# A change to a kernel

A Trainium2 kernel in raw Bass. Each change is traced through the code before it is run; then its result is given, and at the end why.

## The reference

~~~python
import numpy as np
import jax
import jax.numpy as jnp
def _softmax(x, axis=-1):
    return jax.nn.softmax(x, axis=axis)
def _gelu(x):
    return jax.nn.gelu(x, approximate=True)
def _silu(x):
    return jax.nn.silu(x)
def _sigmoid(x):
    return jax.nn.sigmoid(x)
def _layernorm(x, axis=-1, eps=1e-05):
    m = jnp.mean(x, axis=axis, keepdims=True)
    v = jnp.var(x, axis=axis, keepdims=True)
    return (x - m) / jnp.sqrt(v + eps)
def _scatter_add(tgt, idx, src, axis=0):
    return tgt.at[idx].add(src)
def _segment_sum(src, seg, n):
    return jax.ops.segment_sum(src, seg, n)
kernel_name = 'mk_adj_resnorm_d1_adj_r2_64b2d9'
def setup_inputs(seed: int=0):
    np.random.seed(seed)
    _w = jnp.asarray
    def _rec_inputs():
        import jax
        import jax.numpy as jnp
        _gk = jax.random.key(seed)
        x = -0.0002928 + 1 * jax.random.normal(jax.random.fold_in(_gk, 1), (8192, 256), jnp.float32)
        _a = jax.random.bernoulli(jax.random.fold_in(_gk, 2), 0.000244141, (8192, 8192))
        _a = jnp.logical_or(_a, jnp.eye(8192, dtype=bool))
        _af = _a.astype(jnp.float32)
        _af = _af * jax.random.uniform(jax.random.fold_in(_gk, 3), (8192, 8192), jnp.float32, 0.05, 1)
        adj = _af
        return (x, adj)
    x, adj = _rec_inputs()
    def _L0_gnn_setup():
        import jax, jax.numpy as jnp
        import numpy as np
        def _bin_sign(v):
            return jnp.sign(v)
        def _bin_sign_z(v):
            return jnp.maximum(jnp.sign(v), 0.0)
        key = jax.random.key(seed)
        k1, k2, k3 = jax.random.split(key, 3)
        N, D_IN, D_OUT = (4096, 256, 256)
        x = jax.random.normal(k1, (N, D_IN), dtype=jnp.float32)
        support = jax.random.uniform(k2, (N, N), dtype=jnp.float32)
        weight = jax.random.normal(k3, (D_OUT, D_IN), dtype=jnp.float32)
        return {'x': x, 'support': support, 'weight': weight}
    _L0_gnn_all = _L0_gnn_setup()
    _L0_gnn_in = {k: v for k, v in _L0_gnn_all.items() if k in ('weight',)}
    del _L0_gnn_all
    return {'x': x, 'adj': adj, 'L0_gnn_weight': _L0_gnn_in['weight']}
def reference(x, adj, L0_gnn_weight):
    import jax
    import jax.numpy as jnp
    def _L0_gnn_ref(x, support, weight):
        import jax, jax.numpy as jnp
        import numpy as np
        def _bin_sign(v):
            return jnp.sign(v)
        def _bin_sign_z(v):
            return jnp.maximum(jnp.sign(v), 0.0)
        bw = _bin_sign(weight)
        ba = _bin_sign_z(x)
        xw = ba @ bw.T
        out = support @ xw
        return jax.nn.relu(out)
    x = _layernorm(x + _L0_gnn_ref(x, adj, L0_gnn_weight), axis=-1)
    return x
_drawn_inputs = setup_inputs
def setup_inputs(seed=0):
    import zlib
    import numpy as np
    out = dict(_drawn_inputs(seed))
    spreads = {}
    factors = {}
    for name, (base, spread) in spreads.items():
        noise = np.random.default_rng([zlib.crc32(name.encode()), seed]).standard_normal(out[name].shape)
        drawn = base * np.exp(spread * noise) if base else spread * noise
        out[name] = jnp.asarray(drawn.astype(out[name].dtype))
    for name, factor in factors.items():
        out[name] = (out[name] * factor).astype(out[name].dtype)
    return out
~~~

## The kernel

This version passes the check below.

~~~python
import concourse.bass as bass
from concourse import mybir
from contextlib import ExitStack
P = 128
Q = 32
G = P // Q
BANK = 512
def build(nc, x, adj, w, out):
    f32, f32r, bf16 = mybir.dt.float32, mybir.dt.float32r, mybir.dt.bfloat16
    ALU = mybir.AluOpType
    ACT = mybir.ActivationFunctionType
    N, D = x.shape
    MB = BANK
    NT = MB // Q
    MT = MB // P
    NBLK = N // MB
    DH = D // P
    SLOTS = 4
    CH = 8
    KC = N // CH
    KG = KC // G
    KB = KG // Q
    NCHUNK = NBLK * CH
    UK = 2
    UE = UK * MB
    UPC = KB // UK
    UB = CH * UPC
    UNITS = NBLK * UB
    RING = 6
    V_UNITS = 10
    TP = 4
    EPS = 1e-5
    GK = 4
    GROUPS = CH * KB // GK
    UPG = GK // UK
    STEP_BUFS = 2
    EARLY_CASTS = 3
    C4 = D // G
    MEANS_AT, VARS_AT = 8, 16
    TAIL = 4
    HALF = MB // 2
    PIECES = [(NBLK - 1, range(0, MT // 2))] + [(NBLK + i, range(m, m + 1)) for i, m in enumerate(range(MT // 2, MT))]
    kinds = ["V" if n * V_UNITS % UB < V_UNITS else "P" for n in range(UB)] * NBLK
    kinds[1] = "V"
    kinds[UPC * 3:UPC * 3 + 2] = "VP"
    before = {k: [0] * (UNITS + 1) for k in "PV"}
    for n, kind in enumerate(kinds):
        for k in "PV":
            before[k][n + 1] = before[k][n] + (k == kind)
    assert "VV" not in "".join(kinds[1:]) and kinds[-1] == "P"
    def ordinal(n):
        return before[kinds[n]][n]
    HALVED = 3
    UPFRONT = 4
    X_PIECES = [(g * GK, GK) for g in range(HALVED * UPC // UPG)] + [(c * KB, KB) for c in range(HALVED, CH)]
    def piece_of_group(g):
        return [i for i, (first, count) in enumerate(X_PIECES) if first <= g * GK < first + count][0]
    def piece_of_chunk(c):
        return X_PIECES.index((c * KB, KB))
    adj_v = adj.rearrange("(b t i) (c g k) -> b c g i t k", t=NT, i=Q, c=CH, g=G)
    x_turn = x.rearrange("(c g b j) d -> c g j b d", c=CH, g=G, b=KB)
    x_quads = x.rearrange("(b t r) (q c) -> b q r t c", t=NT, r=Q, q=G)
    out_quads = out.rearrange("(b t r) (q c) -> b q r t c", t=NT, r=Q, q=G)
    x_rows = x.rearrange("(b m p) d -> b p m d", m=MT, p=P)
    out_rows = out.rearrange("(b m p) d -> b p m d", m=MT, p=P)
    w_rows = w.rearrange("(a p) i -> p a i", p=P)
    ctx = ExitStack()
    with ctx:
        def sb(name, shape, dt):
            return ctx.enter_context(nc.sbuf_tensor(name, shape, dt))
        def sem(name):
            return ctx.enter_context(nc.semaphore(name))
        with nc.sbuf_tensor("x_sb", [P, CH * KB, D], f32) as x_sb:
            pass
        xw = sb("xw", [P, CH * KB, D], f32r)
        raw = sb("raw", [P, SLOTS, NT * KG], f32)
        turned = sb("turned", [P, TP, UE], f32)
        hi = sb("hi", [P, RING, UE], f32r)
        lo = sb("lo", [P, RING, UE], f32r)
        rows = sb("rows", [P, MT, D], f32)
        rows_e = sb("rows_e", [P, NT, C4], f32)
        relu = sb("relu", [P, DH, MB], f32)
        ident = sb("ident", [P, P], f32)
        ident_b = sb("ident_b", [P, P], bf16)
        stats = sb("stats", [P, MT, 6], f32)
        mv = sb("mv", [P, MT, 2], f32)
        std = sb("std", [P, MT], f32)
        rstd = sb("rstd", [P, MT], f32)
        shift = sb("shift", [P, MT], f32)
        quad = sb("quad", [P, Q], f32)
        quads = sb("quads", [P, P], f32)
        stats_q = sb("stats_q", [P, NT, 6], f32)
        dev_q = sb("dev_q", [P, NT, 2], f32)
        sq_q = sb("sq_q", [P, NT, 2], f32)
        std_q = sb("std_q", [P, NT], f32)
        rstd_q = sb("rstd_q", [P, NT], f32)
        shift_q = sb("shift_q", [P, NT], f32)
        eps = sb("eps", [P, 1], f32)
        warm = sb("warm", [P, 1], f32)
        rows_q = [rows_e[:], rows[:].rearrange("p m d -> p (m d)").rearrange("p (t c) -> p t c", t=NT)]
        flat = [t.rearrange("p a b -> p (a b)") for t in (relu[:], rows[:])]
        cast_x = flat[0].bitcast(bf16).rearrange("p (s k d) -> p s k d", s=STEP_BUFS, k=GK)
        step_xT = flat[1].bitcast(bf16).rearrange("p (s k a n) -> p s k a n", s=2, k=GK, a=DH)
        w_sb, w_neg = (flat[1][:, i * DH * D:(i + 1) * DH * D].rearrange("p (a i) -> p a i", a=DH) for i in range(2))
        sign_w = rows_e[:].rearrange("p t c -> p (t c)").bitcast(bf16)[:, 0:DH * D].rearrange("p (a i) -> p a i", a=DH)
        sign_wT = sb("sign_wT", [P, DH, D], bf16)
        ps = ctx.enter_context(nc.psum_tensor("ps", [P, 8 * BANK], f32))
        acc = [[ps[:, (2 * h + a) * BANK:(2 * h + a + 1) * BANK] for a in range(DH)] for h in range(2)]
        pair = [ps[:, 2 * h * BANK:(2 * h + 2) * BANK].rearrange("p (a t r) -> p a t r", a=DH, t=NT) for h in range(2)]
        sum_means, sum_vars = (ps[:, b * BANK:b * BANK + NT] for b in (6, 7))
        back = ps[:, 6 * BANK:8 * BANK].rearrange("p (m d) -> p m d", m=MT)
        turned_v = ps[:, 4 * BANK:6 * BANK]
        tail = [[ps[:, b * BANK:b * BANK + HALF] for b in banks] for banks in ((0, 1), (4, 5))]
        ps_xw = ps[:, 2 * BANK:4 * BANK].rearrange("p (k d) -> p k d", k=GK)
        ps_xT = [ps[:, b * BANK:(b + 1) * BANK].bitcast(bf16).rearrange("p (k a n) -> p k a n", k=GK, a=DH)
                 for b in (6, 7)]
        ps_wT = ps[:, 4 * BANK:5 * BANK].bitcast(bf16)[:, 0:DH * D].rearrange("p (a d) -> p a d", a=DH)
        w_loaded = sem("w_loaded")
        x_loaded = [sem(f"x_loaded{i}") for i in range(len(X_PIECES))]
        halves_loaded = [sem(f"halves_loaded{i}") for i in range(2 * HALVED)]
        adj_loaded = [sem(f"adj_loaded{s}") for s in range(SLOTS)]
        quads_loaded = [sem(f"quads_loaded{i}") for i in range(2)]
        quads_stored = [sem(f"quads_stored{i}") for i in range(2)]
        rows_loaded = sem("rows_loaded")
        rows_stored = sem("rows_stored")
        zeroed = sem("zeroed")
        eps_set = sem("eps_set")
        idents_made = sem("idents_made")
        w_negs = sem("w_negs")
        signs_made = sem("signs_made")
        signs_turned = sem("signs_turned")
        signs_copied = sem("signs_copied")
        first_cast = sem("first_cast")
        pool_casts = sem("pool_casts")
        casts_made = sem("casts_made")
        casts_turned = sem("casts_turned")
        steps_made = sem("steps_made")
        xw_made = sem("xw_made")
        xw_copied = sem("xw_copied")
        units_turned = sem("units_turned")
        his_made = sem("his_made")
        p_los_made = sem("p_los_made")
        v_los_made = sem("v_los_made")
        units_used = sem("units_used")
        tail_sums = sem("tail_sums")
        mains_copied = sem("mains_copied")
        sums_joined = sem("sums_joined")
        sums_turned = sem("sums_turned")
        quad_made = sem("quad_made")
        quads_made = sem("quads_made")
        means_summed = sem("means_summed")
        devs_made = sem("devs_made")
        squares_made = sem("squares_made")
        parts_made = sem("parts_made")
        vars_summed = sem("vars_summed")
        relus_turned = sem("relus_turned")
        sums_made = sem("sums_made")
        stats_made = sem("stats_made")
        mvs_made = sem("mvs_made")
        stds_made = sem("stds_made")
        rstds_made = sem("rstds_made")
        shifts_made = sem("shifts_made")
        blocks_done = sem("blocks_done")
        tile_done = sem("tile_done")
        tile_stored = sem("tile_stored")
        last_piece_done = sem("last_piece_done")
        block = ctx.enter_context(nc.Block())
        LOWER, UPPER = range(0, G // 2), range(G // 2, G)
        def raw_view(ch):
            return raw[:, ch % SLOTS, :].rearrange("p (t k) -> p t k", t=NT)
        def start_chunk(eng, ch, quadrants):
            for g in quadrants:
                eng.dma_start(raw_view(ch)[g * Q:(g + 1) * Q],
                              adj_v[ch // CH, ch % CH, g]).then_inc(adj_loaded[ch % SLOTS], 16)
        def start_half(eng, i, quadrants):
            ch, t0 = i // 2, i % 2 * NT // 2
            for g in quadrants:
                eng.dma_start(raw_view(ch)[g * Q:(g + 1) * Q, t0:t0 + NT // 2],
                              adj_v[0, ch, g, :, t0:t0 + NT // 2]).then_inc(halves_loaded[i], 16)
        def start_x(eng, i, quadrants):
            first, count = X_PIECES[i]
            c, k = first // KB, first % KB
            for g in quadrants:
                eng.dma_start(x_sb[g * Q:(g + 1) * Q, first:first + count],
                              x_turn[c, g, :, k:k + count]).then_inc(x_loaded[i], 16)
        def issue_at(ch, half):
            if ch == 3:
                return 6 + half
            early = 4 + 2 * half if ch < CH else max(CH + 3 - ch, 0) + half
            return UPC * (ch - SLOTS + 1) + early
        def x_at(c, half):
            return {3: 4 + half, 4: 8}.get(c, UPC * c - 9)
        def start_upfront(eng, side):
            for i in range(1, UPFRONT):
                start_x(eng, i, side)
                if i < UPFRONT - 1:
                    start_half(eng, i, side)
        def start_rest_of_halved(eng, n, side):
            if n == 0:
                start_half(eng, 3, side)
            if n == 1:
                start_x(eng, 4, side)
            if n == 2:
                start_half(eng, 4, side)
            if n == 3:
                start_x(eng, 5, side)
                start_half(eng, 5, side[0:1])
            if n == 4:
                start_half(eng, 5, side[1:2])
        def load_quads(eng, b, side):
            if b >= 2:
                eng.wait_ge(quads_stored[b % 2], b // 2 * G * 16)
            elif b == 0:
                eng.wait_ge(signs_turned, 1)
            else:
                eng.wait_ge(xw_made, GROUPS)
            for q in side:
                eng.dma_start(rows_q[b % 2][q * Q:(q + 1) * Q], x_quads[b, q]).then_inc(quads_loaded[b % 2], 16)
        def store_quads(eng, b, side):
            eng.wait_ge(blocks_done, b + 1)
            for q in side:
                eng.dma_start(out_quads[b, q], rows_q[b % 2][q * Q:(q + 1) * Q]).then_inc(quads_stored[b % 2], 16)
        @block.sync
        def _(sp):
            sp.dma_start(w_sb[:, 0], w_rows[:, 0]).then_inc(w_loaded, 16)
            start_x(sp, 0, LOWER)
            start_half(sp, 0, LOWER)
            start_upfront(sp, LOWER)
            for n in range(UPC + 1):
                sp.wait_ge(units_turned, n + 1)
                start_rest_of_halved(sp, n, LOWER)
            def load_chunk(ch):
                if ch >= SLOTS:
                    sp.wait_ge(units_turned, (ch - SLOTS + 1) * UPC)
                start_chunk(sp, ch, LOWER)
            for c in range(HALVED, CH):
                for half in range(2):
                    sp.wait_ge(units_turned, x_at(c, half) + 1)
                    start_x(sp, piece_of_chunk(c), LOWER[half:half + 1])
                for half in range(2):
                    sp.wait_ge(units_turned, issue_at(c, half) + 1)
                    start_chunk(sp, c, LOWER[half:half + 1])
            for b in range(1, NBLK):
                for c in range(CH):
                    load_chunk(b * CH + c)
                    if c == 0:
                        load_quads(sp, b - 1, LOWER)
                    if c == 3 and b >= 2:
                        store_quads(sp, b - 2, LOWER)
            sp.wait_ge(quads_stored[1], (NBLK - 1) // 2 * G * 16)
            sp.dma_start(rows[:], x_rows[NBLK - 1]).then_inc(rows_loaded, 16)
            store_quads(sp, NBLK - 2, LOWER)
            for b, ms in PIECES[0], PIECES[2]:
                if b == NBLK - 1:
                    sp.wait_ge(blocks_done, NBLK)
                else:
                    sp.wait_ge(last_piece_done, 1)
                sp.dma_start(out_rows[NBLK - 1, :, ms[0]:ms[-1] + 1],
                             rows[:, ms[0]:ms[-1] + 1]).then_inc(rows_stored, 16)
            sp.wait_ge(rows_stored, 2 * 16)
            for i in range(2):
                sp.wait_ge(quads_stored[i], (NBLK - i) // 2 * G * 16)
            sp.wait_ge(tile_stored, 16)
        @block.gpsimd
        def _(pool):
            pool.memset(eps[:], EPS).then_inc(eps_set, 1)
            pool.memset(ident[:], 0.0).then_inc(zeroed, 1)
            pool.memset(ident_b[:], 0.0).then_inc(zeroed, 1)
            pool.wait_ge(zeroed, 2)
            for m in (ident, ident_b):
                pool.affine_select(out=m[:], in_=m[:], compare_op=ALU.not_equal, fill=1.0, base=0,
                                   pattern=[[-1, P]], channel_multiplier=1).then_inc(idents_made, 1)
            for g in range(1, EARLY_CASTS):
                pool.wait_ge(x_loaded[g], G * 16)
                if g >= STEP_BUFS:
                    pool.wait_ge(casts_turned, g - STEP_BUFS + 1)
                pool.tensor_copy(cast_x[:, g % STEP_BUFS], x_sb[:, g * GK:(g + 1) * GK]).then_inc(pool_casts, 1)
            for n in range(UNITS):
                if kinds[n] == "P":
                    pool.wait_ge(his_made, n + 1)
                    pool.tensor_tensor(lo[:, n % RING], turned[:, ordinal(n) % TP], hi[:, n % RING].bitcast(f32),
                                       ALU.subtract).then_inc(p_los_made, 1)
        @block.scalar
        def _(act):
            def cast(n):
                act.wait_ge(x_loaded[piece_of_group(n)], G * 16)
                act.wait_ge(casts_turned, n - STEP_BUFS + 1)
                act.activation(cast_x[:, n % STEP_BUFS], x_sb[:, n * GK:(n + 1) * GK],
                               ACT.Copy).then_inc(casts_made, 1)
            def copy_xw(n):
                act.wait_ge(xw_made, n + 1)
                act.activation(xw[:, n * GK:(n + 1) * GK], ps_xw, ACT.Copy).then_inc(xw_copied, 1)
            def make_hi(n):
                act.wait_ge(units_turned, n + 1)
                if n >= RING:
                    act.wait_ge(units_used, n - RING + 1)
                src = turned[:, ordinal(n) % TP] if kinds[n] == "P" else turned_v
                act.activation(hi[:, n % RING], src, ACT.Copy).then_inc(his_made, 1)
            def make_std(n, ms):
                act.wait_ge(mvs_made, n - NBLK + 2)
                act.activation(std[:, ms], mv[:, ms, 1], ACT.Sqrt, bias=eps[:]).then_inc(stds_made, 1)
            def normalise(n, m, last):
                act.wait_ge(shifts_made, n + 1)
                done = act.activation(rows[:, m], rows[:, m], ACT.Identity,
                                      bias=shift[:, m:m + 1], scale=rstd[:, m:m + 1])
                if last:
                    done.then_inc(blocks_done, 1)
            def ending(b, u):
                if u == 23:
                    act.wait_ge(vars_summed, b + 1)
                    act.activation(std_q[:], sum_vars, ACT.Sqrt, bias=eps[:], scale=1.0 / Q).then_inc(stds_made, 1)
                if 27 <= u < 31:
                    act.wait_ge(shifts_made, b + 1)
                    for t in range((u - 27) * G, (u - 26) * G):
                        row = rows_q[b % 2][:, t]
                        done = act.activation(row, row, ACT.Identity, bias=shift_q[:, t:t + 1], scale=rstd_q[:, t:t + 1])
                    if u == 30:
                        done.then_inc(blocks_done, 1)
                if u == 31:
                    store_quads(act, b, UPPER)
            act.dma_start(w_sb[:, 1], w_rows[:, 1]).then_inc(w_loaded, 16)
            start_x(act, 0, UPPER)
            start_half(act, 0, UPPER)
            act.wait_ge(eps_set, 1)
            act.activation(warm[:], eps[:], ACT.Copy)
            start_upfront(act, UPPER)
            for n in range(UNITS):
                make_hi(n)
                if n == UPC:
                    cast(EARLY_CASTS)
                if n < HALVED * UPC and n % UPC in ((0, UPG) if n < UPC else (0,)):
                    copy_xw(n // UPG)
                if UPC <= n < HALVED * UPC and n % UPC == UPC - 1:
                    copy_xw(n // UPG)
                start_rest_of_halved(act, n, UPPER)
                for c in range(HALVED, CH):
                    for half in range(2):
                        if n == x_at(c, half):
                            start_x(act, piece_of_chunk(c), UPPER[half:half + 1])
                for ch in range(HALVED, NCHUNK):
                    for half in range(2):
                        if n == issue_at(ch, half):
                            start_chunk(act, ch, UPPER[half:half + 1])
                if HALVED * UPC <= n < UB and n % UPG:
                    copy_xw(n // UPG)
                if n < UB and n % UPG and EARLY_CASTS < n // UPG + 2 < GROUPS:
                    cast(n // UPG + 2)
                if n % UB == 20 and n // UB < NBLK - 1:
                    load_quads(act, n // UB, UPPER)
                if n >= UB:
                    ending(n // UB - 1, n % UB)
            act.wait_ge(sums_made, NBLK - 1)
            act.wait_ge(units_used, UNITS - TAIL)
            for a in range(DH):
                act.activation(relu[:, a], acc[(NBLK - 1) % 2][a], ACT.Copy).then_inc(mains_copied, 1)
            n, ms = PIECES[0]
            make_std(n, slice(ms[0], ms[-1] + 1))
            for m in ms:
                normalise(n, m, m == ms[-1])
            for n, ms in PIECES[1:]:
                make_std(n, slice(ms[0], ms[-1] + 1))
            n, ms = PIECES[1]
            m = ms[0]
            act.wait_ge(shifts_made, n + 1)
            act.activation(rows[:, m], rows[:, m], ACT.Identity,
                           bias=shift[:, m:m + 1], scale=rstd[:, m:m + 1]).then_inc(tile_done, 1)
            act.wait_ge(tile_done, 1)
            act.dma_start(out_rows[NBLK - 1, :, m:m + 1], rows[:, m:m + 1]).then_inc(tile_stored, 16)
        @block.vector
        def _(dve):
            dve.wait_ge(w_loaded, DH * 16)
            dve.tensor_scalar(w_neg, w_sb, 0.0, None, ALU.is_lt).then_inc(w_negs, 1)
            dve.wait_ge(w_negs, 1)
            dve.scalar_tensor_tensor(out=sign_w, in0=w_sb, scalar=0.0, in1=w_neg,
                                     op0=ALU.is_gt, op1=ALU.subtract).then_inc(signs_made, 1)
            def make_step(n):
                dve.wait_ge(casts_turned, n + 1)
                if n >= 2:
                    dve.wait_ge(xw_made, n - 1)
                dve.tensor_scalar(step_xT[:, n % 2], ps_xT[n % 2], 0.0, None, ALU.is_gt).then_inc(steps_made, 1)
            def turn(n):
                ch, u = n // UPC, n % UPC
                if ch < HALVED:
                    if u < 2:
                        dve.wait_ge(halves_loaded[2 * ch + u], G * 16)
                elif u == 0:
                    dve.wait_ge(adj_loaded[ch % SLOTS], (ch // SLOTS + (ch % SLOTS >= HALVED)) * G * 16)
                if kinds[n] == "P":
                    dst = turned[:, ordinal(n) % TP]
                    if ordinal(n) >= TP:
                        dve.wait_ge(p_los_made, ordinal(n) - TP + 1)
                else:
                    dst = turned_v
                    if n == 0:
                        dve.wait_ge(signs_copied, 1)
                    else:
                        dve.wait_ge(v_los_made, ordinal(n))
                src = raw[:, ch % SLOTS, :].rearrange("p (t k j) -> p k t j", t=NT, j=Q)
                if ch < HALVED:
                    g, t0 = u // UPG, u % UPG * NT // 2
                    uk, src = GK, src[:, g * GK:(g + 1) * GK, t0:t0 + NT // 2]
                else:
                    uk, src = UK, src[:, u * UK:(u + 1) * UK]
                dve.transpose(dst.rearrange("p (k t j) -> p k t j", k=uk, j=Q), src).then_inc(units_turned, 1)
            def make_lo(n):
                dve.wait_ge(his_made, n + 1)
                dve.tensor_tensor(lo[:, n % RING], turned_v[:, :],
                                  hi[:, n % RING].bitcast(f32), ALU.subtract).then_inc(v_los_made, 1)
            def add_rows(ms):
                dve.tensor_tensor(rows[:, ms], back[:, ms], rows[:, ms], ALU.add).then_inc(sums_made, 1)
            def make_stats(n, m):
                dve.wait_ge(sums_made, n + 1)
                dve.bn_stats(stats[:, m], rows[:, m]).then_inc(stats_made, 1)
            def make_mv(m):
                return dve.bn_aggr(mv[:, m], stats[:, m])
            def make_rstd(n, ms):
                dve.wait_ge(stds_made, n + 1)
                dve.reciprocal(rstd[:, ms], std[:, ms]).then_inc(rstds_made, 1)
            def make_shift(n, ms):
                dve.wait_ge(rstds_made, n + 1)
                dve.scalar_tensor_tensor(out=shift[:, ms], in0=mv[:, ms, 0], scalar=-1.0, in1=rstd[:, ms],
                                         op0=ALU.mult, op1=ALU.mult).then_inc(shifts_made, 1)
            def ending(b, u):
                means, parts = stats_q[:, :, 1::3], stats_q[:, :, 2::3]
                back_q = flat[0].rearrange("p (t c) -> p t c", t=NT)
                if u == 7:
                    dve.wait_ge(units_used, (b + 1) * UB)
                    dve.wait_ge(sums_made, b)
                    dve.transpose(flat[0].rearrange("p (t a j) -> p a t j", t=NT, a=DH), pair[b % 2]).then_inc(sums_turned, 1)
                if u == 8:
                    dve.wait_ge(sums_turned, b + 1)
                    dve.wait_ge(quads_loaded[b % 2], (b // 2 + 1) * G * 16)
                    dve.scalar_tensor_tensor(out=rows_q[b % 2], in0=back_q, scalar=0.0, in1=rows_q[b % 2],
                                             op0=ALU.max, op1=ALU.add).then_inc(sums_made, 1)
                if 9 <= u < 13:
                    dve.wait_ge(sums_made, b + 1)
                    for t in range((u - 9) * G, (u - 8) * G):
                        dve.bn_stats(stats_q[:, t], rows_q[b % 2][:, t]).then_inc(stats_made, 1)
                if u == 16:
                    dve.wait_ge(means_summed, b + 1)
                    for e in range(2):
                        last = dve.tensor_tensor(dev_q[:, :, e], stats_q[:, :, 1 + 3 * e], sum_means, ALU.subtract)
                    last.then_inc(devs_made, 1)
                if u == 17:
                    dve.wait_ge(devs_made, b + 1)
                    dve.tensor_tensor(sq_q[:], dev_q[:], dev_q[:], ALU.mult).then_inc(squares_made, 1)
                if u == 18:
                    dve.wait_ge(squares_made, b + 1)
                    dve.scalar_tensor_tensor(out=dev_q[:], in0=sq_q[:], scalar=float(Q), in1=parts,
                                             op0=ALU.mult, op1=ALU.add).then_inc(parts_made, 1)
                if u == 25:
                    dve.wait_ge(stds_made, b + 1)
                    dve.reciprocal(rstd_q[:], std_q[:]).then_inc(rstds_made, 1)
                if u == 26:
                    dve.wait_ge(rstds_made, b + 1)
                    dve.scalar_tensor_tensor(out=shift_q[:], in0=sum_means, scalar=-1.0, in1=rstd_q[:],
                                             op0=ALU.mult, op1=ALU.mult).then_inc(shifts_made, 1)
            def make_quads():
                dve.wait_ge(idents_made, 2)
                dve.tensor_reduce(quad[:], ident[:].rearrange("p (q r) -> p r q", q=G), mybir.AxisListType.X,
                                  ALU.add).then_inc(quad_made, 1)
                dve.wait_ge(quad_made, 1)
                for q in range(G):
                    last = dve.tensor_scalar(quads[:, q * Q:(q + 1) * Q], quad[:], 1.0 / (G * 2), None, ALU.mult)
                last.then_inc(quads_made, 1)
            dve.wait_ge(x_loaded[0], G * 16)
            dve.tensor_copy(cast_x[:, 0], x_sb[:, 0:GK]).then_inc(first_cast, 1)
            dve.wait_ge(signs_turned, 1)
            for i in range(DH):
                last = dve.tensor_copy(sign_wT[:, i].rearrange("p (a q j) -> p a q j", a=DH, q=G),
                                       ps_wT[:, i].rearrange("p (q a j) -> p a q j", q=G, a=DH))
            last.then_inc(signs_copied, 1)
            make_step(0)
            turn(0)
            for n in range(1, UNITS):
                rows_later = n < HALVED * UPC and n % UPC == 1
                if rows_later and kinds[n - 1] == "V":
                    make_lo(n - 1)
                if n == 1:
                    make_step(1)
                turn(n)
                if kinds[n - 1] == "V" and not rows_later and not (n < UB and n % UPC == 0):
                    make_lo(n - 1)
                g = n // UPG
                if n < UB and n % UPG == 0 and g % 2 and g > 1:
                    make_step(g)
                if n < UB and n % UPC == UPC - 1:
                    if kinds[n] == "V":
                        make_lo(n)
                    if g + 1 < GROUPS:
                        make_step(g + 1)
                if n == UB - 2:
                    make_quads()
                if n >= UB:
                    ending(n // UB - 1, n % UB)
            dve.wait_ge(rows_loaded, 16)
            def count(n, ms):
                for m in ms:
                    make_stats(n, m)
                dve.wait_ge(stats_made, (NBLK - 1) * NT + ms[-1] + 1)
                for m in ms:
                    last = make_mv(m)
                last.then_inc(mvs_made, 1)
            def join(i, a):
                half = slice(i * HALF, (i + 1) * HALF)
                dve.wait_ge(mains_copied, a + 1)
                dve.wait_ge(tail_sums, i * DH + a + 1)
                dve.tensor_tensor(relu[:, a, half], tail[i][a], relu[:, a, half], ALU.add).then_inc(sums_joined, 1)
            def add_piece(n, ms):
                dve.wait_ge(relus_turned, (ms[-1] // 2 + 1) * 2)
                piece = slice(ms[0], ms[-1] + 1)
                dve.scalar_tensor_tensor(out=rows[:, piece], in0=back[:, piece], scalar=0.0, in1=rows[:, piece],
                                         op0=ALU.max, op1=ALU.add).then_inc(sums_made, 1)
                count(n, ms)
            join(0, 0)
            join(0, 1)
            n, ms = PIECES[0]
            add_piece(n, ms)
            join(1, 0)
            join(1, 1)
            make_rstd(n, slice(ms[0], ms[-1] + 1))
            make_shift(n, slice(ms[0], ms[-1] + 1))
            for n, ms in PIECES[1:]:
                add_piece(n, ms)
            n, ms = PIECES[1]
            make_rstd(n, slice(ms[0], ms[-1] + 1))
            make_shift(n, slice(ms[0], ms[-1] + 1))
            n, ms = PIECES[2]
            make_rstd(n, slice(ms[0], ms[-1] + 1))
            dve.wait_ge(rstds_made, n + 1)
            m = ms[0]
            dve.tensor_scalar(rows[:, m], rows[:, m], mv[:, m, 0:1], rstd[:, m:m + 1],
                              ALU.subtract, ALU.mult).then_inc(last_piece_done, 1)
        @block.tensor
        def _(pe):
            pe.wait_ge(idents_made, 2)
            pe.wait_ge(signs_made, 1)
            for a in range(DH):
                for i in range(DH):
                    last = pe.transpose(ps_wT[:, i, a * P:(a + 1) * P], sign_w[:, a, i * P:(i + 1) * P], ident_b[:])
            last.then_inc(signs_turned, 1)
            def turn_step(n):
                if n == 0:
                    pe.wait_ge(first_cast, 1)
                elif n < EARLY_CASTS:
                    pe.wait_ge(pool_casts, n)
                else:
                    pe.wait_ge(casts_made, n - EARLY_CASTS + 1)
                if n >= 2:
                    pe.wait_ge(steps_made, n - 1)
                for k in range(GK):
                    for i in range(DH):
                        last = pe.transpose(ps_xT[n % 2][:, k, i], cast_x[:, n % STEP_BUFS, k, i * P:(i + 1) * P],
                                            ident_b[:])
                last.then_inc(casts_turned, 1)
            def make_xw(n):
                pe.wait_ge(steps_made, n + 1)
                if n >= 1:
                    pe.wait_ge(xw_copied, n)
                for k in range(GK):
                    for i in range(DH):
                        last = pe.matmul(ps_xw[:, k], step_xT[:, n % 2, k, i], sign_wT[:, i],
                                         start=(i == 0), stop=(i == DH - 1))
                last.then_inc(xw_made, 1)
            def use_unit(n):
                b, u = n // UB, n % UB
                if b == 0 and u % UPG == 0:
                    pe.wait_ge(xw_copied, u // UPG + 1)
                if u == 0 and b >= 2:
                    pe.wait_ge(sums_turned, b - 1)
                pe.wait_ge(p_los_made if kinds[n] == "P" else v_los_made, ordinal(n) + 1)
                last_step = CH * KB - 1 - (TAIL * UK if b == NBLK - 1 else 0)
                def half_product(k, a, part):
                    step, n0 = u // UPG * GK + k, u % UPG * MB // 2
                    return pe.matmul(acc[b % 2][a][:, n0:n0 + MB // 2], xw[:, step, a * P:(a + 1) * P],
                                     part[:, n % RING, k * MB // 2:(k + 1) * MB // 2],
                                     start=(n == 0 and k == 0 and part is hi), stop=False)
                def product(k, a, part):
                    step = u * UK + k
                    return pe.matmul(acc[b % 2][a], xw[:, step, a * P:(a + 1) * P],
                                     part[:, n % RING, k * MB:(k + 1) * MB],
                                     start=(step == 0 and part is hi),
                                     stop=(step == last_step and part is lo))
                if n < HALVED * UPC:
                    for k in range(GK):
                        for a in range(DH):
                            for part in (hi, lo):
                                last = half_product(k, a, part)
                else:
                    for k in range(UK):
                        for a in range(DH):
                            for part in (hi, lo):
                                last = product(k, a, part)
                last.then_inc(units_used, 1)
            def use_tail():
                for i in range(2):
                    n0 = i * HALF
                    for n in range(UNITS - TAIL, UNITS):
                        if i == 0:
                            pe.wait_ge(p_los_made if kinds[n] == "P" else v_los_made, ordinal(n) + 1)
                        if i == 1 and n == UNITS - TAIL:
                            pe.wait_ge(v_los_made, ordinal(UNITS - 3) + 1)
                        def product(k, a, part):
                            step = n % UB * UK + k
                            return pe.matmul(tail[i][a], xw[:, step, a * P:(a + 1) * P],
                                             part[:, n % RING, k * MB + n0:k * MB + n0 + HALF],
                                             start=(n == UNITS - TAIL and k == 0 and part is hi),
                                             stop=(step == CH * KB - 1 and part is lo))
                        if n < UNITS - 1:
                            for k in range(UK):
                                for a in range(DH):
                                    for part in (hi, lo):
                                        product(k, a, part)
                        else:
                            for a in range(DH):
                                for k in range(UK):
                                    for part in (hi, lo):
                                        last = product(k, a, part)
                                last.then_inc(tail_sums, 1)
                        if i == 1 and n == UNITS - TAIL:
                            turn_piece(0)
                turn_piece(1)
            def turn_piece(i):
                for a in range(DH):
                    pe.wait_ge(sums_joined, i * DH + a + 1)
                    for m in range(i * MT // 2, (i + 1) * MT // 2):
                        last = pe.transpose(back[:, m].rearrange("p (q a j) -> p a q j", q=G, a=DH)[:, a],
                                            relu[:, a, m * P:(m + 1) * P], ident[:])
                        if a == DH - 1:
                            last.then_inc(relus_turned, 1)
            def add_means(b):
                if b == 0:
                    pe.wait_ge(quads_made, 1)
                pe.wait_ge(stats_made, (b + 1) * NT)
                if b:
                    pe.wait_ge(shifts_made, b)
                for e in range(2):
                    last = pe.matmul(sum_means, quads[:], stats_q[:, :, 1 + 3 * e], start=(e == 0), stop=(e == 1))
                last.then_inc(means_summed, 1)
            def add_vars(b):
                pe.wait_ge(parts_made, b + 1)
                if b:
                    pe.wait_ge(stds_made, b)
                for e in range(2):
                    last = pe.matmul(sum_vars, quads[:], dev_q[:, :, e], start=(e == 0), stop=(e == 1))
                last.then_inc(vars_summed, 1)
            turn_step(0)
            pe.wait_ge(signs_copied, 1)
            make_xw(0)
            turn_step(1)
            for n in range(UNITS - TAIL):
                use_unit(n)
                if n < UB and n % UPG == 0:
                    g = n // UPG
                    if g + 1 < GROUPS:
                        make_xw(g + 1)
                    if g + 2 < GROUPS:
                        turn_step(g + 2)
                if n >= UB and n % UB == MEANS_AT:
                    add_means(n // UB - 1)
                if n >= UB and n % UB == VARS_AT:
                    add_vars(n // UB - 1)
            pe.wait_ge(sums_turned, NBLK - 1)
            pe.wait_ge(shifts_made, NBLK - 1)
            use_tail()
_INS = ['x', 'adj', 'L0_gnn_weight']
_OUTS = [((8192, 256), 'float32')]
def kernel(**inputs):
    import numpy as _np
    import concourse.bacc as _bacc
    from concourse import mybir as _mybir
    from concourse.bass_utils import run_bass_kernel_spmd as _run
    nc = _bacc.Bacc("TRN2", target_bir_lowering=False, num_devices=1)
    arrays, args = {}, []
    for name in _INS:
        a = _np.ascontiguousarray(inputs[name])
        arrays[f"in_{name}_dram"] = a
        args.append(nc.dram_tensor(f"in_{name}_dram", a.shape, _mybir.dt.from_np(a.dtype), kind="ExternalInput").ap())
    for i, (shape, dtype) in enumerate(_OUTS):
        dt = _mybir.dt.from_np(_np.dtype(dtype))
        args.append(nc.dram_tensor(f"out_{i}_dram", shape, dt, kind="ExternalOutput").ap())
    build(nc, *args)
    r = _run(nc, [arrays], core_ids=[0])
    got = tuple(r.results[0][f"out_{i}_dram"] for i in range(len(_OUTS)))
    return got[0]
~~~

## The check

Each version is built for the chip and then run in the instruction-level simulator with its race detector on. The run must end, and the outputs must be finite and agree with the reference within bounds. A version can fail by a data race, a semaphore race, a deadlock, NaN or inf, wrong values, a read of memory that it has not written, or a refusal by the build. The simulator fills memory that was never written with NaN and refuses most reads of bytes that still belong to an earlier tile.

## Change 1, to the kernel above

~~~diff
--- before.py
+++ after.py
@@ -36,7 +36,6 @@
     STEP_BUFS = 2
     EARLY_CASTS = 3
     C4 = D // G
-    MEANS_AT, VARS_AT = 8, 16
     TAIL = 4
     HALF = MB // 2
     PIECES = [(NBLK - 1, range(0, MT // 2))] + [(NBLK + i, range(m, m + 1)) for i, m in enumerate(range(MT // 2, MT))]
@@ -87,16 +86,15 @@
         std = sb("std", [P, MT], f32)
         rstd = sb("rstd", [P, MT], f32)
         shift = sb("shift", [P, MT], f32)
-        quad = sb("quad", [P, Q], f32)
-        quads = sb("quads", [P, P], f32)
         stats_q = sb("stats_q", [P, NT, 6], f32)
-        dev_q = sb("dev_q", [P, NT, 2], f32)
-        sq_q = sb("sq_q", [P, NT, 2], f32)
-        std_q = sb("std_q", [P, NT], f32)
-        rstd_q = sb("rstd_q", [P, NT], f32)
-        shift_q = sb("shift_q", [P, NT], f32)
+        scale_q = sb("scale_q", [P, 2, NT], f32)
         eps = sb("eps", [P, 1], f32)
         warm = sb("warm", [P, 1], f32)
+        in0 = relu.rearrange("p a b -> p (a b)")[0:Q]
+        near = in0[:, 0:NT * G * 6].rearrange("p (t q s) -> p t q s", t=NT, q=G)
+        mv_q = in0[:, 384:384 + NT * 2].rearrange("p (t e) -> p t e", t=NT)
+        std_q, neg_q = in0[:, 416:416 + NT], in0[:, 432:432 + NT]
+        fin_q = in0[:, 448:448 + NT * 2].rearrange("p (e t) -> p e t", e=2)
         rows_q = [rows_e[:], rows[:].rearrange("p m d -> p (m d)").rearrange("p (t c) -> p t c", t=NT)]
         flat = [t.rearrange("p a b -> p (a b)") for t in (relu[:], rows[:])]
         cast_x = flat[0].bitcast(bf16).rearrange("p (s k d) -> p s k d", s=STEP_BUFS, k=GK)
@@ -107,7 +105,6 @@
         ps = ctx.enter_context(nc.psum_tensor("ps", [P, 8 * BANK], f32))
         acc = [[ps[:, (2 * h + a) * BANK:(2 * h + a + 1) * BANK] for a in range(DH)] for h in range(2)]
         pair = [ps[:, 2 * h * BANK:(2 * h + 2) * BANK].rearrange("p (a t r) -> p a t r", a=DH, t=NT) for h in range(2)]
-        sum_means, sum_vars = (ps[:, b * BANK:b * BANK + NT] for b in (6, 7))
         back = ps[:, 6 * BANK:8 * BANK].rearrange("p (m d) -> p m d", m=MT)
         turned_v = ps[:, 4 * BANK:6 * BANK]
         tail = [[ps[:, b * BANK:b * BANK + HALF] for b in banks] for banks in ((0, 1), (4, 5))]
@@ -146,13 +143,12 @@
         mains_copied = sem("mains_copied")
         sums_joined = sem("sums_joined")
         sums_turned = sem("sums_turned")
-        quad_made = sem("quad_made")
-        quads_made = sem("quads_made")
-        means_summed = sem("means_summed")
-        devs_made = sem("devs_made")
-        squares_made = sem("squares_made")
-        parts_made = sem("parts_made")
-        vars_summed = sem("vars_summed")
+        relus_made = sem("relus_made")
+        stats_near = sem("stats_near")
+        mvs_near = sem("mvs_near")
+        negs_made = sem("negs_made")
+        fins_made = sem("fins_made")
+        fins_spread = sem("fins_spread")
         relus_turned = sem("relus_turned")
         sums_made = sem("sums_made")
         stats_made = sem("stats_made")
@@ -207,18 +203,18 @@
                 start_half(eng, 5, side[0:1])
             if n == 4:
                 start_half(eng, 5, side[1:2])
-        def load_quads(eng, b, side):
+        def load_quads(eng, b):
             if b >= 2:
                 eng.wait_ge(quads_stored[b % 2], b // 2 * G * 16)
             elif b == 0:
                 eng.wait_ge(signs_turned, 1)
             else:
                 eng.wait_ge(xw_made, GROUPS)
-            for q in side:
+            for q in range(G):
                 eng.dma_start(rows_q[b % 2][q * Q:(q + 1) * Q], x_quads[b, q]).then_inc(quads_loaded[b % 2], 16)
-        def store_quads(eng, b, side):
+        def store_quads(eng, b):
             eng.wait_ge(blocks_done, b + 1)
-            for q in side:
+            for q in range(G):
                 eng.dma_start(out_quads[b, q], rows_q[b % 2][q * Q:(q + 1) * Q]).then_inc(quads_stored[b % 2], 16)
         @block.sync
         def _(sp):
@@ -244,12 +240,12 @@
                 for c in range(CH):
                     load_chunk(b * CH + c)
                     if c == 0:
-                        load_quads(sp, b - 1, LOWER)
+                        load_quads(sp, b - 1)
                     if c == 3 and b >= 2:
-                        store_quads(sp, b - 2, LOWER)
+                        store_quads(sp, b - 2)
             sp.wait_ge(quads_stored[1], (NBLK - 1) // 2 * G * 16)
             sp.dma_start(rows[:], x_rows[NBLK - 1]).then_inc(rows_loaded, 16)
-            store_quads(sp, NBLK - 2, LOWER)
+            store_quads(sp, NBLK - 2)
             for b, ms in PIECES[0], PIECES[2]:
                 if b == NBLK - 1:
                     sp.wait_ge(blocks_done, NBLK)
@@ -300,24 +296,36 @@
                 act.wait_ge(mvs_made, n - NBLK + 2)
                 act.activation(std[:, ms], mv[:, ms, 1], ACT.Sqrt, bias=eps[:]).then_inc(stds_made, 1)
             def normalise(n, m, last):
-                act.wait_ge(shifts_made, n + 1)
+                act.wait_ge(shifts_made, n - NBLK + 2)
                 done = act.activation(rows[:, m], rows[:, m], ACT.Identity,
                                       bias=shift[:, m:m + 1], scale=rstd[:, m:m + 1])
                 if last:
                     done.then_inc(blocks_done, 1)
             def ending(b, u):
-                if u == 23:
-                    act.wait_ge(vars_summed, b + 1)
-                    act.activation(std_q[:], sum_vars, ACT.Sqrt, bias=eps[:], scale=1.0 / Q).then_inc(stds_made, 1)
-                if 27 <= u < 31:
-                    act.wait_ge(shifts_made, b + 1)
-                    for t in range((u - 27) * G, (u - 26) * G):
+                if u == RING - 1:
+                    act.wait_ge(units_used, (b + 1) * UB)
+                    for a in range(DH):
+                        act.activation(acc[b % 2][a], acc[b % 2][a], ACT.Relu).then_inc(relus_made, 1)
+                if u == 19:
+                    act.wait_ge(stats_made, (b + 1) * NT)
+                    for q in range(G):
+                        act.activation(near[:, :, q], stats_q[q * Q:(q + 1) * Q], ACT.Copy).then_inc(stats_near, 1)
+                if u == 24:
+                    act.wait_ge(mvs_near, (b + 1) * NT)
+                    act.activation(std_q, mv_q[:, :, 1], ACT.Sqrt, bias=eps[0:Q]).then_inc(stds_made, 1)
+                    act.activation(neg_q, mv_q[:, :, 0], ACT.Copy, scale=-1.0).then_inc(negs_made, 1)
+                if u == 27:
+                    act.wait_ge(fins_made, b + 1)
+                    for q in range(G):
+                        act.activation(scale_q[q * Q:(q + 1) * Q], fin_q, ACT.Copy).then_inc(fins_spread, 1)
+                if u >= 28:
+                    act.wait_ge(fins_spread, (b + 1) * G)
+                    for t in range((u - 28) * G, (u - 27) * G):
                         row = rows_q[b % 2][:, t]
-                        done = act.activation(row, row, ACT.Identity, bias=shift_q[:, t:t + 1], scale=rstd_q[:, t:t + 1])
-                    if u == 30:
+                        done = act.activation(row, row, ACT.Identity, bias=scale_q[:, 1, t:t + 1],
+                                              scale=scale_q[:, 0, t:t + 1])
+                    if u == UB - 1:
                         done.then_inc(blocks_done, 1)
-                if u == 31:
-                    store_quads(act, b, UPPER)
             act.dma_start(w_sb[:, 1], w_rows[:, 1]).then_inc(w_loaded, 16)
             start_x(act, 0, UPPER)
             start_half(act, 0, UPPER)
@@ -345,8 +353,6 @@
                     copy_xw(n // UPG)
                 if n < UB and n % UPG and EARLY_CASTS < n // UPG + 2 < GROUPS:
                     cast(n // UPG + 2)
-                if n % UB == 20 and n // UB < NBLK - 1:
-                    load_quads(act, n // UB, UPPER)
                 if n >= UB:
                     ending(n // UB - 1, n % UB)
             act.wait_ge(sums_made, NBLK - 1)
@@ -361,7 +367,7 @@
                 make_std(n, slice(ms[0], ms[-1] + 1))
             n, ms = PIECES[1]
             m = ms[0]
-            act.wait_ge(shifts_made, n + 1)
+            act.wait_ge(shifts_made, n - NBLK + 2)
             act.activation(rows[:, m], rows[:, m], ACT.Identity,
                            bias=shift[:, m:m + 1], scale=rstd[:, m:m + 1]).then_inc(tile_done, 1)
             act.wait_ge(tile_done, 1)
@@ -421,48 +427,31 @@
                 dve.scalar_tensor_tensor(out=shift[:, ms], in0=mv[:, ms, 0], scalar=-1.0, in1=rstd[:, ms],
                                          op0=ALU.mult, op1=ALU.mult).then_inc(shifts_made, 1)
             def ending(b, u):
-                means, parts = stats_q[:, :, 1::3], stats_q[:, :, 2::3]
-                back_q = flat[0].rearrange("p (t c) -> p t c", t=NT)
                 if u == 7:
-                    dve.wait_ge(units_used, (b + 1) * UB)
-                    dve.wait_ge(sums_made, b)
+                    dve.wait_ge(relus_made, (b + 1) * DH)
+                    if b:
+                        dve.wait_ge(fins_spread, b * G)
                     dve.transpose(flat[0].rearrange("p (t a j) -> p a t j", t=NT, a=DH), pair[b % 2]).then_inc(sums_turned, 1)
-                if u == 8:
+                if u == 9:
                     dve.wait_ge(sums_turned, b + 1)
                     dve.wait_ge(quads_loaded[b % 2], (b // 2 + 1) * G * 16)
-                    dve.scalar_tensor_tensor(out=rows_q[b % 2], in0=back_q, scalar=0.0, in1=rows_q[b % 2],
-                                             op0=ALU.max, op1=ALU.add).then_inc(sums_made, 1)
-                if 9 <= u < 13:
+                    dve.tensor_tensor(rows_q[b % 2], flat[0].rearrange("p (t c) -> p t c", t=NT), rows_q[b % 2],
+                                      ALU.add).then_inc(sums_made, 1)
+                if 10 <= u < 18:
                     dve.wait_ge(sums_made, b + 1)
-                    for t in range((u - 9) * G, (u - 8) * G):
+                    for t in range((u - 10) * 2, (u - 9) * 2):
                         dve.bn_stats(stats_q[:, t], rows_q[b % 2][:, t]).then_inc(stats_made, 1)
-                if u == 16:
-                    dve.wait_ge(means_summed, b + 1)
-                    for e in range(2):
-                        last = dve.tensor_tensor(dev_q[:, :, e], stats_q[:, :, 1 + 3 * e], sum_means, ALU.subtract)
-                    last.then_inc(devs_made, 1)
-                if u == 17:
-                    dve.wait_ge(devs_made, b + 1)
-                    dve.tensor_tensor(sq_q[:], dev_q[:], dev_q[:], ALU.mult).then_inc(squares_made, 1)
-                if u == 18:
-                    dve.wait_ge(squares_made, b + 1)
-                    dve.scalar_tensor_tensor(out=dev_q[:], in0=sq_q[:], scalar=float(Q), in1=parts,
-                                             op0=ALU.mult, op1=ALU.add).then_inc(parts_made, 1)
+                if 20 <= u < 24:
+                    dve.wait_ge(stats_near, (b + 1) * G)
+                    for t in range((u - 20) * G, (u - 19) * G):
+                        dve.bn_aggr(mv_q[:, t], near[:, t].rearrange("p q s -> p (q s)")).then_inc(mvs_near, 1)
                 if u == 25:
                     dve.wait_ge(stds_made, b + 1)
-                    dve.reciprocal(rstd_q[:], std_q[:]).then_inc(rstds_made, 1)
+                    dve.reciprocal(fin_q[:, 0], std_q).then_inc(rstds_made, 1)
                 if u == 26:
                     dve.wait_ge(rstds_made, b + 1)
-                    dve.scalar_tensor_tensor(out=shift_q[:], in0=sum_means, scalar=-1.0, in1=rstd_q[:],
-                                             op0=ALU.mult, op1=ALU.mult).then_inc(shifts_made, 1)
-            def make_quads():
-                dve.wait_ge(idents_made, 2)
-                dve.tensor_reduce(quad[:], ident[:].rearrange("p (q r) -> p r q", q=G), mybir.AxisListType.X,
-                                  ALU.add).then_inc(quad_made, 1)
-                dve.wait_ge(quad_made, 1)
-                for q in range(G):
-                    last = dve.tensor_scalar(quads[:, q * Q:(q + 1) * Q], quad[:], 1.0 / (G * 2), None, ALU.mult)
-                last.then_inc(quads_made, 1)
+                    dve.wait_ge(negs_made, b + 1)
+                    dve.tensor_tensor(fin_q[:, 1], neg_q, fin_q[:, 0], ALU.mult).then_inc(fins_made, 1)
             dve.wait_ge(x_loaded[0], G * 16)
             dve.tensor_copy(cast_x[:, 0], x_sb[:, 0:GK]).then_inc(first_cast, 1)
             dve.wait_ge(signs_turned, 1)
@@ -489,8 +478,6 @@
                         make_lo(n)
                     if g + 1 < GROUPS:
                         make_step(g + 1)
-                if n == UB - 2:
-                    make_quads()
                 if n >= UB:
                     ending(n // UB - 1, n % UB)
             dve.wait_ge(rows_loaded, 16)
@@ -628,22 +615,6 @@
                                             relu[:, a, m * P:(m + 1) * P], ident[:])
                         if a == DH - 1:
                             last.then_inc(relus_turned, 1)
-            def add_means(b):
-                if b == 0:
-                    pe.wait_ge(quads_made, 1)
-                pe.wait_ge(stats_made, (b + 1) * NT)
-                if b:
-                    pe.wait_ge(shifts_made, b)
-                for e in range(2):
-                    last = pe.matmul(sum_means, quads[:], stats_q[:, :, 1 + 3 * e], start=(e == 0), stop=(e == 1))
-                last.then_inc(means_summed, 1)
-            def add_vars(b):
-                pe.wait_ge(parts_made, b + 1)
-                if b:
-                    pe.wait_ge(stds_made, b)
-                for e in range(2):
-                    last = pe.matmul(sum_vars, quads[:], dev_q[:, :, e], start=(e == 0), stop=(e == 1))
-                last.then_inc(vars_summed, 1)
             turn_step(0)
             pe.wait_ge(signs_copied, 1)
             make_xw(0)
@@ -656,12 +627,7 @@
                         make_xw(g + 1)
                     if g + 2 < GROUPS:
                         turn_step(g + 2)
-                if n >= UB and n % UB == MEANS_AT:
-                    add_means(n // UB - 1)
-                if n >= UB and n % UB == VARS_AT:
-                    add_vars(n // UB - 1)
             pe.wait_ge(sums_turned, NBLK - 1)
-            pe.wait_ge(shifts_made, NBLK - 1)
             use_tail()
 _INS = ['x', 'adj', 'L0_gnn_weight']
 _OUTS = [((8192, 256), 'float32')]
~~~

### Trace

1. The diff, in order.
   - MEANS_AT, VARS_AT and the PE calls that used them go.
   - SBUF: `quad`, `quads`, `dev_q`, `sq_q`, `std_q`, `rstd_q`, `shift_q` go. `scale_q` [128,2,16] comes. `near`, `mv_q`, `std_q`, `neg_q`, `fin_q` become views of `relu` on partitions 0..31.
   - PSUM: `sum_means` and `sum_vars` (banks 6, 7) go.
   - Semaphores: seven go; `relus_made`, `stats_near`, `mvs_near`, `negs_made`, `fins_made`, `fins_spread` come.
   - `load_quads`/`store_quads` cover all four quadrants, from SP only.
   - ACT: `shifts_made` targets are lowered and `ending` is rewritten with an in-place Relu on `acc`.
   - DVE: `ending` is rewritten and `make_quads` goes.
   - PE: `add_means`, `add_vars` and the final `shifts_made` wait go.

2. Constants: NBLK=16, NT=16, CH=8, KB=8, UPC=4, UB=32, UNITS=512, GROUPS=16, RING=6, G=4. The endings run for b=0..14 at units 32(b+1)+u.

3. The views. `near` needs 16*4*6=384 columns, so 0..383. `mv_q` takes 384..415, `std_q` 416..431, `neg_q` 432..447, `fin_q` 448..479. They are disjoint and lie inside 1024 columns. `x_sb` and `xw` are allocated before every removed buffer, so their 64 KiB per partition overlay is unchanged. SBUF use shrinks.

4. Relu in place. ACT at u=5 waits `units_used, (b+1)*UB`; for b=0 that is 32, which `make_hi(37)` already demanded (37-6+1=32). `acc[0]` is banks 0 and 1, while PE is writing block 1 in banks 2 and 3. Could PE restart banks 0 and 1 early? Block b>=2 waits `sums_turned, b-1`, and that transpose waits `relus_made, (b+1)*DH`. For block 2: Relu, transpose, then PE. ACT writes 4-byte values to PSUM, which the Trainium skill's PSUM page permits. The first hi matmul has `start`, so the rectified values are not accumulated onto. Closed by the `sums_turned` wait.

5. DVE u=7 lost `units_used` and `sums_made, b`. For b=0, `relu` last held `cast_x`, read by PE. `relus_made >= 2` follows ACT's wait on `units_used >= 32`, and PE issued its casts' transposes before the last block-0 unit; the skill's TensorE page says matmuls complete in program order. For b=1, `fins_spread >= 4` means all four spreads of block 0 finished, hence `fins_made`, `mvs_near`, `stats_near`, `stats_made` and the block-0 add before them. At b=14 the target is 56, reached after block 13. All readers of the overlay are covered.

6. Is `near` written over sums still being read? DVE adds at u=9, with `sums_turned` and `quads_loaded` waited. The bn_stats at u=10..17 wait `sums_made, b+1`, two per trip, 16 in all. ACT at u=19 waits `stats_made, (b+1)*16`: 16, 32, ..., 240. The copies follow the add. The four copies move 32 partitions from quadrant q to quadrant 0; both sides are [32,16,6].

7. Can the next bn_stats overwrite `stats_q` while ACT reads it? DVE waited `stats_near, (b+1)*4` at u=20 of the same ending, before the next block's u=10. Closed.

8. Values. Partition q*32+r, slot t, holds row t*32+r, columns 64q..64q+63. `near[r,t,q]` gathers four records of six, two halves with count 32 each. `bn_aggr` takes 24 contiguous numbers per t and yields mean and variance over 256. The old expression was the sum of 32*dev² plus parts, over 8 and over 32, which is the same variance. ReLU before the transpose equals max after it.

9. The small chain. Aggregations at u=20..23 total 16. ACT u=24 waits `mvs_near, (b+1)*16` and writes `std_q` (+1) and `neg_q` (+1). DVE u=25 waits `stds_made, b+1` and writes `fin_q[:,0]`. At u=26 it waits `rstds_made` and `negs_made`, then writes `fin_q[:,1]` = -mean*rstd. ACT u=27 waits `fins_made, b+1` and spreads [32,2,16] four times. At u=28 it waits `fins_spread, (b+1)*4`, covering the same-engine read of pointer operands that can otherwise be stale. Scale is index 0 and bias index 1, matching. Both SBUF inputs of the u=26 product start at partition 0, so no quadrant mismatch.

10. Is `scale_q` overwritten under a reader? Its readers at u=28..31 and writer at the next u=27 are both ACT. The skill's PSUM page gives ScalarE a strict FIFO, and many round trips through `units_used` lie between. t covers (31-28)*4..15 on the last trip; `blocks_done` rises at u=31.

11. Circular waits? ACT u=5 needs PE at 32(b+1), which needs earlier los and, for b>=2, `sums_turned, b-1`. DVE u=7 needs ACT u=5, whose `make_hi` needs turns already issued. ACT u=19 needs DVE u=17; DVE u=20 needs ACT u=19; ACT u=24 needs DVE u=23; DVE u=25 needs ACT u=24; ACT u=27 needs DVE u=26. DVE issues `turn(n)` before each ending, and P turns look four ordinals back. No cycle.

12. DMA counts. SP loads block b-1 at loop b, c=0, and stores b-2 at c=3. Each gives 4*16=64. Loading block 2 (loop 3) waits `quads_stored[0] >= 64`, whose store was issued in loop 2. The store waits `blocks_done, b-1`, reached at unit 32b-1, while SP has just waited for 32b turns; ACT gets there without the next chunk. Final totals: `quads_stored[1]` 7*64 and `quads_stored[0]` 8*64, matching the last waits. Block 13 is stored before `rows` is reloaded. The early guards `signs_turned` and `xw_made, 16` remain for blocks 0 and 1. No second batch is outstanding on one semaphore at a wait.

13. Tail counts. `shifts_made` now rises only in `make_shift`: 1 for n=15, 2 for n=16; waits `n-NBLK+2` give 1 and 2. `stds_made` and `rstds_made` enter at 15, `sums_made` at 15, `stats_made` at 240, `blocks_done` at 15: all still match. ACT's mains copy writes `relu`; its waits for `fins_made` and then `fins_spread, 60` precede it, so block 14's views are dead.

14. PE's removed `shifts_made` wait protected banks 6 and 7 from `back`; those banks now have no ending user. Banks 0 and 1 for `tail[0]` stay behind `sums_turned, 15`. Banks 4 and 5 keep the `v_los_made` wait.

15. Is `relu.rearrange` on the tensor itself acceptable, where other lines write `relu[:]`? The programming notes show rearrange called on a tensor, so the printed text gives no refusal.

16. Forecast: the riskiest new access is the u=7 transpose over a buffer now also holding the statistics views; `dve.wait_ge(fins_spread, b * G)` closes it. The relowered counts agree everywhere traced. A pass is expected, with the handle's rearrange and the 24-number `bn_aggr` as small leftovers.

Verdict before the run: it passes the check (chance of passing: 88 in 100).

### Result

The version passed the check.

## Why change 1 passed

A near version deadlocked:

~~~text
DeadlockException: Deadlock detected!
simulate(): machine quiescent with 14 timeline(s) still parked — deadlock:
  Core 0: ACT waits for DVE, DVE waits for ACT.
  Core 0: ACT is stuck at I-3798 (Activation, kernel.py:300): shifts_made (Sem163) is 1 and must be >= 16. DVE I-6204 (TensorScalarPtr, kernel.py:427) would add 1, but comes 1 instruction after I-6202, where DVE is stuck. What has yet to be added would bring it only to 2.
  Core 0: DVE is stuck at I-6202 (Reciproc
~~~

From that version to this one:

~~~diff
--- before.py
+++ after.py
@@ -297,5 +297,5 @@
                 act.activation(std[:, ms], mv[:, ms, 1], ACT.Sqrt, bias=eps[:]).then_inc(stds_made, 1)
             def normalise(n, m, last):
-                act.wait_ge(shifts_made, n + 1)
+                act.wait_ge(shifts_made, n - NBLK + 2)
                 done = act.activation(rows[:, m], rows[:, m], ACT.Identity,
                                       bias=shift[:, m:m + 1], scale=rstd[:, m:m + 1])
@@ -368,5 +368,5 @@
             n, ms = PIECES[1]
             m = ms[0]
-            act.wait_ge(shifts_made, n + 1)
+            act.wait_ge(shifts_made, n - NBLK + 2)
             act.activation(rows[:, m], rows[:, m], ACT.Identity,
                            bias=shift[:, m:m + 1], scale=rstd[:, m:m + 1]).then_inc(tile_done, 1)
~~~

The change could most easily have broken in the tail's counts on `shifts_made`. The per-block ending used to add 1 for each of 15 blocks, so the tail began at 15. The new ending signals `fins_made` and `fins_spread` instead, and only `make_shift` still adds: 1 for piece 15, then 2 for piece 16. In the passing version both ACT waits read `n - NBLK + 2`, that is 1 and 2.

The near version kept `n + 1`. Its message says `shifts_made` "is 1 and must be >= 16", which is `normalise` with n=15, and that pending increments "would bring it only to 2". The target was therefore out of reach. DVE parked at a Reciprocal; from the code this is likely `make_rstd` for piece 16, waiting on `stds_made`, which ACT adds in `make_std` after the blocked `normalise`. The second wait would have asked for 17; not run, since ACT stopped earlier.

In the original kernel `n + 1` was right, because the 15 per-block increments came first. The rule, from the code and the message: a wait's target must be at least the total its semaphore has when the awaited step is done, and can never exceed the total of all increments that the code still makes. Another new hazard, the u=7 transpose over the overlay on `relu`, is held by `dve.wait_ge(fins_spread, b * G)` and `relus_made`.

The trace in hindsight. The forecast was right. Step 13 decided it: it recounted `shifts_made` as 1 and 2 against `n - NBLK + 2`, and found that `stds_made`, `rstds_made` and `sums_made` still enter the tail at 15, `stats_made` at 240 and `blocks_done` at 15. The near run confirms the first of these counts. The doubts left open in steps 15 and 16, `relu.rearrange` on the tensor and the 24-number `bn_aggr`, are settled by the pass as far as build and simulator go; a chip run is not shown. Step 15 leaned on an example rather than on a rule.

To carry over. When a change moves or removes increments of a semaphore that later code also waits on with absolute counts, recount every remaining wait from the increments that are left, and check which semaphores kept their old base.
